# A change to a kernel

A Trainium2 kernel in raw Bass. Each change is traced through the code before it is run; then its result is given, and at the end why.

## The inputs

From the reference program:

~~~python
kernel_name = 'mk_macaron_d1_jaxref_r8_3f3598'
~~~

The reference program's inputs, by name, type and shape:

~~~text
L0_attn_x: float32 [2, 1024, 128]
L0_attn_q_w1: float32 [128, 128]
L0_attn_q_b1: float32 [128]
L0_attn_q_w2: float32 [128, 128]
L0_attn_q_b2: float32 [128]
L0_attn_k_w1: float32 [128, 128]
L0_attn_k_b1: float32 [128]
L0_attn_k_w2: float32 [128, 128]
L0_attn_k_b2: float32 [128]
L0_attn_v_w: float32 [128, 128]
L0_attn_v_b: float32 [128]
L0_attn_g_w: float32 [128, 128]
L0_attn_g_b: float32 [128]
L0_attn_p_w: float32 [128, 128]
L0_attn_p_b: float32 [128]
L0_ffn_cn_w1: float32 [128, 128]
L0_ffn_cn_b1: float32 [128]
L0_ffn_cn_w2: float32 [128, 64]
L0_ffn_cn_b2: float32 [64]
L0_ffn_cn_w3: float32 [64, 32]
L0_ffn_cn_b3: float32 [32]
L0_ffn_cn_w4: float32 [32, 1]
L0_ffn_cn_b4: float32 [1]
L0_ffn_gc_w1: float32 [128, 64]
L0_ffn_gc_b1: float32 [64]
L0_ffn_gc_w2: float32 [64, 32]
L0_ffn_gc_b2: float32 [32]
L0_ffn_gc_w3: float32 [32, 1]
L0_ffn_gc_b3: float32 [1]
L0_ffn_adaptive_range: float32 [1]
~~~

## The kernel

This version passes the check below. Parts that the changes do not touch are left out, as marked.

~~~python
import concourse.bass as bass
import concourse.mybir as mybir
from concourse.alu_op_type import AluOpType as ALU
from contextlib import ExitStack
B, N, D, H = 2, 1024, 128, 16
HD = D // H
SLOTS = B * N // D
T = N // SLOTS
GROUPS, GS = 4, SLOTS // 4
GW = GS * D
CYCLES = 3
ITEMS = CYCLES * GROUPS
SCALE = HD ** -0.5
EPS = 1e-5
EXP_TOP = 2.0 ** 60
BASE_COUPLING = 0.1
EARLY = dict(ident=(0, 128), w1=(128, 256), w1t=(256, 384), vec=(384, 400), sel=(400, 402))
NET = dict(w2=(0, 64), w3=(64, 128), w4=(128, 132), gc1=(132, 196), gc2=(196, 228), gc3=(228, 229))
ATT = dict(q1=(0, 128), k1=(128, 256), v=(256, 384), g=(384, 512), q2=(512, 640), k2=(640, 768),
           p=(768, 896), mask=(896, 1024), ones=(1024, 1152))
VEC = dict(b1=0, b2=1, b3=2, q1=3, k1=4, v=5, b4=6, gc1=7, gc2=8, gc3=9, range=10)
# ... lines 22 to 24 left out
def build(nc, x, early, net, att, rows, out):
    f32, bf16 = mybir.dt.float32, mybir.dt.bfloat16
    ACT = mybir.ActivationFunctionType
    scratch = nc.dram_tensor("x_mid_scratch", (B * N, D), f32).ap()
    with ExitStack() as ctx:
        def sb(name, shape, dt=f32):
            return ctx.enter_context(nc.sbuf_tensor(name, shape, dt))
        def sem(name):
            return ctx.enter_context(nc.semaphore(name))
# ... lines 34 to 37 left out
        def E(name):
            return early_sb[:, EARLY[name][0]:EARLY[name][1]]
        def W(name, parts=128):
            return net_sb[0:parts, NET[name][0]:NET[name][1]]
        def A(name):
            return att_sb[:, ATT[name][0]:ATT[name][1]]
        def vec(name, parts=128):
            at = EARLY["vec"][0] + VEC[name]
            return early_sb[0:parts, at:at + 1]
        ident = E("ident")
        derived = sb("derived", [128, 4])
        half_b4, half_gb3, range_07, range_03 = (derived[:, i:i + 1] for i in range(4))
        minus_half = sb("minus_half", [128, GS])
        ones_bf = sb("ones_bf", [128, 128], bf16)
        row_rest = sb("row_rest", [3, 4 * D])
        row_hi = sb("row_hi", [3, 4 * D], bf16)
        row_mid = sb("row_mid", [3, 4 * D], bf16)
        row_lo = sb("row_lo", [3, 4 * D], bf16)
        row_pick = sb("row_pick", [3, 4 * D])
        row_part = sb("row_part", [3, 4 * D])
        bias_rows = sb("bias_rows", [128, 4 * D], bf16)
        x_in = sb("x_in", [128, SLOTS, D])
        x_mid = sb("x_mid", [128, SLOTS, D])
        x_att = sb("x_att", [128, SLOTS, D])
        x_out = sb("x_out", [128, SLOTS, D])
        ln = sb("ln", [128, SLOTS, D])
        tln = sb("tln", [128, SLOTS, D])
# ... lines 65 to 79 stand in the diff
        h1q = sb("h1q", [128, B, SLOTS, T])
        h1k = sb("h1k", [128, B, SLOTS, T])
        vT = sb("vT", [128, B, SLOTS, T])
        gate = sb("gate", [128, SLOTS, D])
        qk = sb("qk", [128, 8, GS, D])
        am = sb("am", [128, B, D])
        ai = sb("ai", [128, B, D])
        zr = sb("zr", [128, B, D])
        zi = sb("zi", [128, B, D])
        mix = sb("mix", [128, B, D])
        og = sb("og", [128, H, SLOTS, HD])
        ogT = sb("ogT", [128, H, D])
        bank = [ctx.enter_context(nc.psum_tensor(f"bank{i}", [128, 512], f32)) for i in range(8)]
        trans_ps = bank[0:2]
        pq_ps = bank[2:4]
        l2_ps, l3_ps, l4_ps, gf_ps = bank[4:8]
        x_loaded = [sem(f"x_loaded{g}") for g in range(GROUPS)]
        early_loaded, net_loaded, att_loaded, rows_loaded = (
            sem(n) for n in ("early_loaded", "net_loaded", "att_loaded", "rows_loaded"))
# ... lines 99 to 108 stand in the diff
        proj1_done, proj1_read, qk_done, exp_done, clamp_done, log_done, soft_done = (
            sem(n) for n in ("proj1_done", "proj1_read", "qk_done", "exp_done", "clamp_done", "log_done",
                             "soft_done"))
        a_done, am_ready, zsum_done, mix_ready, mixed_done, og_ready, proj_done, x_att_ready = (
# ... lines 113 to 121 stand in the diff
            return 20 + hg
        LN_SRC = [x_in, x_mid, x_att]
        def group(t, g):
            return t[:, GS * g:GS * g + GS]
        block = ctx.enter_context(nc.Block())
        @block.sync
        def _(sp):
            x_v = x.rearrange("(p s) f -> p s f", p=128)
            for g in range(GROUPS):
                sp.dma_start(group(x_in, g), x_v[:, GS * g:GS * g + GS, :]).then_inc(x_loaded[g], 16)
            sp.dma_start(rows_sb[:, :], rows).then_inc(rows_loaded, 16)
            sp.dma_start(att_sb[:, :], att).then_inc(att_loaded, 16)
            s_v = scratch.rearrange("(p s) f -> p s f", p=128)
            for g in range(GROUPS):
                sp.wait_ge(x_mid_ready, g + 1)
                sp.dma_start(s_v[:, GS * g:GS * g + GS, :], group(x_mid, g)).then_inc(x_mid_stored, 16)
            sp.wait_ge(x_mid_stored, 16 * GROUPS)
            for b in range(B):
                sp.dma_start(x_att[T * b:T * b + T, :, :],
                             scratch[N * b:N * b + N, :].rearrange("(h t) f -> t h f", t=T)
                             ).then_inc(x_att_loaded, 16)
            for g in range(GROUPS):
                sp.wait_ge(x_out_ready, g + 1)
                for b in range(B):
                    dst = out[N * b + GS * T * g:N * b + GS * T * (g + 1), :].rearrange("(h t) f -> t h f", t=T)
                    sp.dma_start(dst, x_out[T * b:T * b + T, GS * g:GS * g + GS, :]).then_inc(out_stored, 16)
            sp.wait_ge(out_stored, 16 * GROUPS * B)
        @block.gpsimd
        def _(pool):
            steps = [0]
            def then(ins):
# ... lines 153 to 204 stand in the diff
            then(nc.gpsimd.tensor_copy(row_mid[:, :], row_rest[:, :]))
            then(nc.gpsimd.tensor_tensor(row_rest[:, :], row_rest[:, :], row_mid[:, :], ALU.subtract))
            then(nc.gpsimd.tensor_scalar(row_pick[:, :], row_hi[:, :], ident[0:3, 0:1], 0.0, ALU.mult, ALU.add))
            then(nc.gpsimd.tensor_scalar(row_part[:, :], row_mid[:, :], ident[0:3, 1:2], 0.0, ALU.mult, ALU.add))
            then(nc.gpsimd.tensor_tensor(row_pick[:, :], row_pick[:, :], row_part[:, :], ALU.add))
            then(nc.gpsimd.tensor_scalar(row_part[:, :], row_rest[:, :], ident[0:3, 2:3], 0.0, ALU.mult, ALU.add))
            nc.gpsimd.tensor_tensor(bias_rows[0:3, :], row_pick[:, :], row_part[:, :],
# ... lines 212 to 225 stand in the diff
            act.dma_start(net_sb[:, :], net).then_inc(net_loaded, 16)
            nc.scalar.preload_act_table_set("gelu_and_others")
            def take_transposed(use, dst, func=ACT.Identity, bias=0.0):
                act.wait_ge(trans_done, use + 1)
                nc.scalar.activation(dst, trans_ps[use % 2][:, :], func, bias=bias).then_inc(trans_read, 1)
            def gelu1(f, s):
                n = ITEMS * f + s
                if n >= 2:
                    act.wait_ge(l2_done, n - 1)
                take_transposed(use_pre(f, s), h1[:, n % 2], ACT.Gelu, vec("b1"))
            def gelu2(f, s):
                n = ITEMS * f + s
                act.wait_ge(l2_done, n + 1)
                if n >= 2:
                    act.wait_ge(l3_done, n - 1)
                nc.scalar.activation(h2[:, n % 2], l2_ps[:, 0:GW // 2], ACT.Gelu,
                                     bias=vec("b2")).then_inc(gelu2_done, 1)
            def gelu3(f, s):
                n = ITEMS * f + s
                act.wait_ge(l3_done, n + 1)
                if n >= 2:
                    act.wait_ge(l4_done, n - 1)
                nc.scalar.activation(h3[:, n % 2], l3_ps[:, 0:GW // 4], ACT.Gelu,
                                     bias=vec("b3")).then_inc(gelu3_done, 1)
            def tanh(f, s):
                n = ITEMS * f + s
# ... lines 252 to 264 stand in the diff
                else:
# ... lines 266 to 294 stand in the diff
            for g in range(GROUPS):
                take_transposed(use_ln_att(g), lnT[:, GW * g:GW * g + GW])
                for i, (dst, bias) in enumerate(((h1q, vec("q1")), (h1k, vec("k1")), (vT, vec("v")), (gate, 0.0))):
                    act.wait_ge(proj1_done, 4 * g + i + 1)
                    if i == 3:
                        d, src = group(dst, g).rearrange("p s e -> p (s e)"), bank[2 + i][:, :]
                    else:
                        d = dst[:, :, GS * g:GS * g + GS, :].rearrange("p b s t -> p s b t")
                        src = bank[2 + i][:, :].rearrange("p (s b t) -> p s b t", s=GS, b=B)
                    nc.scalar.activation(d, src, ACT.Gelu, bias=bias).then_inc(proj1_read, 1)
            nc.scalar.preload_act_table_set("natural_log_exp_and_others")
            for n in range(8 + 2):
# ... lines 307 to 310 left out
                if n >= 2:
                    act.wait_ge(clamp_done, n - 1)
                    e = qk[:, n - 2].rearrange("p s e -> p (s e)")
                    nc.scalar.activation(e, e, ACT.Ln, bias=1.0).then_inc(log_done, 1)
            nc.scalar.preload_act_table_set("gelu_and_others")
            for hg in range(GROUPS):
                take_transposed(use_og(hg), group(ogT, hg).rearrange("p h e -> p (h e)"))
            ffn(1)
        @block.vector
        def _(dve):
            steps = [0]
            def then(ins):
                steps[0] += 1
                ins.then_inc(dve_step, 1)
                dve.wait_ge(dve_step, steps[0])
            def bn_stats(n):
                layer, g = divmod(n, GROUPS)
                if layer == 0:
                    dve.wait_ge(x_loaded[g], 16)
                else:
                    dve.wait_ge((x_mid_ready, x_att_ready)[layer - 1], g + 1)
# ... lines 332 to 402 stand in the diff
                    update(f, s)
            bn_stats(0)
            bn_stats(1)
            for g in range(GROUPS):
# ... lines 407 to 422 stand in the diff
            def mix_second(b):
                dve.wait_ge(zsum_done, b + 1)
                nc.vector.tensor_scalar(zr[:, b], bank[6 + b][:, D:2 * D], float(D), None, ALU.add)
                dve.wait_ge(am_ready, b + 1)
                then(nc.vector.tensor_tensor(ai[:, b], am[:, b], ident, ALU.add))
                then(nc.vector.reciprocal(zi[:, b], zr[:, b]))
                nc.vector.tensor_tensor(mix[:, b], ai[:, b], zi[:, b], ALU.mult).then_inc(mix_ready, 1)
            dve.wait_ge(att_loaded, 16)
            for n in range(8 + 3):
                if n >= 3:
                    dve.wait_ge(log_done, n - 2)
                    e = qk[:, n - 3].rearrange("p s e -> p (s e)")
# ... lines 435 to 442 left out
                    mix_second(0)
            mix_first(1)
            mix_second(1)
            for g in range(GROUPS):
                dve.wait_ge(mixed_done, g + 1)
                nc.vector.tensor_tensor(og[:, :, GS * g:GS * g + GS, :].rearrange("p h j n -> p j h n"),
                                        bank[2 + g][:, :].rearrange("p (j h n) -> p j h n", j=GS, h=H),
                                        group(gate, g).rearrange("p j (h n) -> p j h n", h=H),
                                        ALU.mult).then_inc(og_ready, 1)
            dve.wait_ge(x_att_loaded, 16 * B)
            for hg in range(GROUPS):
                dve.wait_ge(proj_done, hg + 1)
# ... lines 455 to 467 stand in the diff
        @block.tensor
        def _(pe):
            def transpose_group(use, tiles):
                if use >= 2:
                    pe.wait_ge(trans_read, use - 1)
                for j, tile in enumerate(tiles):
                    last = nc.tensor.transpose(trans_ps[use % 2][:, D * j:D * j + D], tile, ident)
                last.then_inc(trans_done, 1)
            def transpose_ln(layer, g, use):
                pe.wait_ge(ln_ready, GROUPS * layer + g + 1)
# ... lines 478 to 486 stand in the diff
                                                early_sb[:, EARLY["w1"][0]:EARLY["w1t"][1]],
                                                start=True, stop=True)
                    last.then_inc(pq_done, 1)
# ... lines 490 to 497 stand in the diff
                    tiles = [pre[:, GS * g + j] for j in range(GS)]
                transpose_group(use_pre(f, s), tiles)
            def layer2(f, s):
                n = ITEMS * f + s
                pe.wait_ge(trans_read, use_pre(f, s) + 1)
                if n:
                    pe.wait_ge(gelu2_done, n)
                if n == ITEMS:
                    pe.wait_ge(x_att_ready, 3)
                for half in range(2):
                    last = nc.tensor.matmul(l2_ps[64 * half:64 * half + 64, 0:GW // 2], W("w2"),
                                            h1[:, n % 2, GW // 2 * half:GW // 2 * (half + 1)],
                                            start=True, stop=True)
                last.then_inc(l2_done, 1)
            def layer3(f, s):
                n = ITEMS * f + s
                pe.wait_ge(gelu2_done, n + 1)
                if n:
                    pe.wait_ge(gelu3_done, n)
                if n == ITEMS:
                    pe.wait_ge(x_att_ready, 4)
                for half in range(2):
                    last = nc.tensor.matmul(l3_ps[64 * half:64 * half + 64, 0:D], W("w3"),
                                            h2[:, n % 2, D * half:D * half + D], start=True, stop=True)
                last.then_inc(l3_done, 1)
            def layer4(f, s):
                n = ITEMS * f + s
                pe.wait_ge(gelu3_done, n + 1)
                if n:
                    pe.wait_ge(tanh_done, n)
# ... lines 528 to 569 stand in the diff
                                 start=True, stop=False, skip_group_check=True)
                for j, tile in enumerate(tiles):
                    last = nc.tensor.matmul(dst[:, D * j:D * j + D], tile, weights, start=False,
                                            stop=(j == GS - 1), skip_group_check=True)
                return last
            pe.wait_ge(early_loaded, 16)
            pe.wait_ge(net_loaded, 16)
            pe.wait_ge(signs_ready, 2)
            ffn(0)
            pe.wait_ge(gelu2_done, ITEMS)
            pe.wait_ge(gelu3_done, ITEMS)
            pe.wait_ge(att_loaded, 16)
            pe.wait_ge(bias_rows_ready, 1)
            for g in range(GROUPS):
                transpose_ln(1, g, use_ln_att(g))
                pe.wait_ge(trans_read, use_ln_att(g) + 1)
                for i, name in enumerate(("q1", "k1", "v")):
                    if g:
                        pe.wait_ge(proj1_read, 4 * (g - 1) + i + 1)
                    nc.tensor.matmul(bank[2 + i][:, :], A(name), lnT[:, GW * g:GW * g + GW],
# ... lines 590 to 592 left out
                biased(bank[5], "g", [lnT[:, D * (GS * g + j):D * (GS * g + j + 1)] for j in range(GS)],
                       A("g")).then_inc(proj1_done, 1)
            def softplus_inputs(i):
                b, u = divmod(i, 2)
                for x_, (h, row) in enumerate(((h1q, "q2"), (h1k, "k2"))):
# ... lines 598 to 604 left out
                    biased(bank[2 + n % 4], row, tiles, A(row)).then_inc(qk_done, 1)
            def product_qk(i):
                b, u = divmod(i, 2)
                pe.wait_ge(soft_done, 2 * i + 2)
                if i == 0:
                    pe.wait_ge(tanh_done, ITEMS)
                for j in range(GS):
                    last = nc.tensor.matmul(bank[6 + b][:, 0:D], qk[:, 2 * i + 1, j], qk[:, 2 * i, j],
                                            start=(u == 0 and j == 0), stop=(u == 1 and j == GS - 1))
                if u == 1:
                    last.then_inc(a_done, 1)
            def z_sum(b):
                pe.wait_ge(am_ready, b + 1)
                nc.tensor.matmul(bank[6 + b][:, D:2 * D], A("ones"), am[:, b], start=True,
                                 stop=True).then_inc(zsum_done, 1)
            softplus_inputs(0)
            softplus_inputs(1)
            product_qk(0)
            softplus_inputs(2)
            product_qk(1)
            softplus_inputs(3)
            z_sum(0)
            product_qk(2)
            product_qk(3)
# ... lines 629 to 643 stand in the diff
            ffn(1)
def kernel(**inputs):
    import numpy as np
    import concourse.bacc as bacc
    from concourse import mybir as mb
    from concourse.bass_utils import run_bass_kernel_spmd
    a = {k.replace("L0_", "", 1): np.asarray(v) for k, v in inputs.items()}
    early = np.zeros((128, width(EARLY)), np.float32)
    net = np.zeros((128, width(NET)), np.float32)
    att = np.zeros((128, width(ATT)), np.float32)
    def put(dst, table, name, value, row=0, col=0):
        c = table[name][0] + col
        dst[row:row + value.shape[0], c:c + value.shape[1]] = value
# ... lines 657 to 660 left out
    for b in range(B):
        early[T * b:T * b + T, EARLY["sel"][0] + b] = 1.0 / N
    columns = dict(b1=(a["ffn_cn_b1"], 1), b2=(a["ffn_cn_b2"], 2), b3=(a["ffn_cn_b3"], 4),
                   q1=(a["attn_q_b1"], 1), k1=(a["attn_k_b1"], 1), v=(a["attn_v_b"], 1), b4=(a["ffn_cn_b4"], 128),
                   gc1=(a["ffn_gc_b1"], 1), gc2=(a["ffn_gc_b2"], 1), gc3=(a["ffn_gc_b3"], 128),
                   range=(a["ffn_adaptive_range"], 128))
    for name, (value, times) in columns.items():
        v = np.tile(value, times)
        early[0:v.shape[0], EARLY["vec"][0] + VEC[name]] = v
# ... lines 670 to 681 left out
    arrays = dict(x=np.ascontiguousarray(a["attn_x"].reshape(B * N, D)), early=early, net=net, att=att,
# ... lines 683 to 686 left out
    out = nc.dram_tensor("out_x", (B * N, D), mb.dt.float32, kind="ExternalOutput").ap()
    build(nc, *args, out)
    r = run_bass_kernel_spmd(nc, [{f"in_{k}": v for k, v in arrays.items()}], core_ids=[0])
    return r.results[0]["out_x"].reshape(B, N, D)
~~~

## The check

Each version is built for the chip and then run in the instruction-level simulator with its race detector on. The run must end, and the outputs must be finite and agree with the reference within bounds. A version can fail by a data race, a semaphore race, a deadlock, NaN or inf, wrong values, a read of memory that it has not written, or a refusal by the build. The simulator fills memory that was never written with NaN and refuses most reads of bytes that still belong to an earlier tile.

## Change 1, to the kernel above

~~~diff
--- before.py
+++ after.py
@@ -65,15 +65,16 @@
         lnT = sb("lnT", [128, SLOTS * D])
         pq = sb("pq", [128, SLOTS, 2, D])
         pre = sb("pre", [128, SLOTS, D])
-        ln_sum = sb("ln_sum", [128, GROUPS, D])
-        sum_half = sb("sum_half", [128, GROUPS, 2, D])
+        rot = sb("rot", [128, SLOTS, D])
+        token_sum = sb("token_sum", [128, 2, GROUPS, B])
         stats = sb("stats", [128, 3 * GROUPS, GS, 6])
-        small = sb("small", [128, 3 * GROUPS, 9, GS])
+        moments = sb("moments", [128, 3 * GROUPS, GS, 2])
+        small = sb("small", [128, 3 * GROUPS, 4, GS])
         h1 = sb("h1", [128, 2, GW])
         h2 = sb("h2", [128, 2, GW // 2])
         h3 = sb("h3", [128, 2, GW // 4])
         tf = sb("tf", [128, 2 * ITEMS, GS])
-        coef = sb("coef", [128, 2 * GROUPS, 12, GS])
+        coef = sb("coef", [128, 2 * GROUPS, 16, GS])
         gf = sb("gf", [128, 2, 8])
         g2x = sb("g2x", [32, 2, 128])
         alpha = sb("alpha", [128, 2])
@@ -99,10 +100,12 @@
         x_mid_stored, x_att_loaded, out_stored = (sem(n) for n in ("x_mid_stored", "x_att_loaded", "out_stored"))
         consts_ready, signs_ready, bias_rows_ready, pool_step, dve_step = (
             sem(n) for n in ("consts_ready", "signs_ready", "bias_rows_ready", "pool_step", "dve_step"))
-        stats_ready, rstd_ready, ln_ready, tln_ready, ln_sum_ready = (
-            sem(n) for n in ("stats_ready", "rstd_ready", "ln_ready", "tln_ready", "ln_sum_ready"))
-        trans_done, trans_read, pq_done, pq_lo_read, pq_hi_read = (
-            sem(n) for n in ("trans_done", "trans_read", "pq_done", "pq_lo_read", "pq_hi_read"))
+        stats_ready, moments_ready, rstd_ready, ln_ready, tln_ready = (
+            sem(n) for n in ("stats_ready", "moments_ready", "rstd_ready", "ln_ready", "tln_ready"))
+        trans_done, trans_read, pq_done, pq_read = (
+            sem(n) for n in ("trans_done", "trans_read", "pq_done", "pq_read"))
+        coupling_ready, rot_ready, finish_coef_ready, twisted_ready = (
+            sem(n) for n in ("coupling_ready", "rot_ready", "finish_coef_ready", "twisted_ready"))
         pre_ready, l2_done, gelu2_done, l3_done, gelu3_done, l4_done, tanh_done = (
             sem(n) for n in ("pre_ready", "l2_done", "gelu2_done", "l3_done", "gelu3_done", "l4_done", "tanh_done"))
         gf_pe, gf_act, x_mid_ready, x_out_ready = (sem(n) for n in ("gf_pe", "gf_act", "x_mid_ready", "x_out_ready"))
@@ -113,9 +116,9 @@
             sem(n) for n in ("a_done", "am_ready", "zsum_done", "mix_ready", "mixed_done", "og_ready",
                              "proj_done", "x_att_ready"))
         def use_ln(f, g):
-            return 24 * f + 2 * g
+            return 24 * f + (0, 1, 3, 5)[g]
         def use_pre(f, s):
-            return 24 * f + (2 * s + 1 if s < GROUPS else GROUPS + s)
+            return 24 * f + ((2, 4, 6, 7)[s] if s < GROUPS else GROUPS + s)
         def use_ln_att(g):
             return 16 + g
         def use_og(hg):
@@ -153,52 +156,55 @@
                 steps[0] += 1
                 ins.then_inc(pool_step, 1)
                 pool.wait_ge(pool_step, steps[0])
-            def rstd(n):
-                st, o = stats[:, n], small[:, n]
-                pool.wait_ge(stats_ready, n + 1)
-                both = o[:, 0:2].rearrange("p k s -> p s k")
-                then(nc.gpsimd.tensor_tensor(both, st[:, :, 1:3], st[:, :, 4:6], ALU.add))
-                then(nc.gpsimd.tensor_tensor(o[:, 2], st[:, :, 1], st[:, :, 4], ALU.subtract))
-                then(nc.gpsimd.tensor_tensor(o[:, 3], o[:, 2], o[:, 2], ALU.mult))
-                then(nc.gpsimd.tensor_scalar(o[:, 4], o[:, 1], 4.0 / D, 4.0 * EPS, ALU.mult, ALU.add))
-                then(nc.gpsimd.tensor_tensor(o[:, 5], o[:, 4], o[:, 3], ALU.add))
-                then(nc.gpsimd.tensor_tensor(o[:, 6], o[:, 5], minus_half[:, :], ALU.pow))
-                then(nc.gpsimd.tensor_tensor(o[:, 8], o[:, 6], o[:, 0], ALU.mult))
-                nc.gpsimd.tensor_tensor(o[:, 7], o[:, 6], o[:, 6], ALU.add).then_inc(rstd_ready, 1)
-            def sum_slots(f, g):
-                pool.wait_ge(ln_ready, 8 * f + g + 1)
-                src = group(ln, g)
-                then(nc.gpsimd.tensor_tensor(sum_half[:, g], src[:, 0:2], src[:, 2:4], ALU.add))
-                nc.gpsimd.tensor_tensor(ln_sum[:, g], sum_half[:, g, 0], sum_half[:, g, 1],
-                                        ALU.add).then_inc(ln_sum_ready, 1)
-            def twist(f, g):
-                src = group(ln, g).rearrange("p s (q e) -> p s q e", q=4)
-                dst = group(tln, g).rearrange("p s (q e) -> p s q e", q=4)
-                nc.gpsimd.tensor_copy(dst[:, :, 0], src[:, :, 2])
-                nc.gpsimd.tensor_copy(dst[:, :, 3], src[:, :, 1])
-                nc.gpsimd.tensor_scalar(dst[:, :, 1], src[:, :, 3], -1.0, 0.0, ALU.mult, ALU.add)
-                nc.gpsimd.tensor_scalar(dst[:, :, 2], src[:, :, 0], -1.0, 0.0, ALU.mult, ALU.add
-                                        ).then_inc(tln_ready, 1)
+            def rstd(n, apply):
+                mv, o = moments[:, n], small[:, n]
+                pool.wait_ge(moments_ready, n + 1)
+                nc.gpsimd.tensor_scalar(o[:, 0], mv[:, :, 0], -1.0, 0.0, ALU.mult, ALU.add)
+                then(nc.gpsimd.tensor_scalar(o[:, 1], mv[:, :, 1], 1.0, EPS, ALU.mult, ALU.add))
+                then(nc.gpsimd.tensor_tensor(o[:, 2], o[:, 1], minus_half[:, :], ALU.pow))
+                ins = nc.gpsimd.tensor_tensor(o[:, 3], o[:, 2], o[:, 0], ALU.mult)
+                ins.then_inc(rstd_ready, 1)
+                if apply:
+                    pool.wait_ge(rstd_ready, n + 1)
+                    layer, g = divmod(n, GROUPS)
+                    for j in range(GS):
+                        last = nc.gpsimd.tensor_scalar(ln[:, GS * g + j], LN_SRC[layer][:, GS * g + j],
+                                                       o[:, 2, j:j + 1], o[:, 3, j:j + 1], ALU.mult, ALU.add)
+                    last.then_inc(ln_ready, 1)
+            def rotate(f, g):
+                pool.wait_ge(coupling_ready, ITEMS * f + g + 1)
+                for j in range(GS):
+                    at = GS * g + j
+                    last = nc.gpsimd.tensor_scalar(rot[:, at], pq[:, at, 0], coef[:, GROUPS * f + g, 0, j:j + 1],
+                                                   -1.0, ALU.mult, ALU.mult)
+                then(last)
+                nc.gpsimd.tensor_tensor(group(rot, g), group(rot, g), group(pq, g)[:, :, 1],
+                                        ALU.add).then_inc(rot_ready, 1)
+            def scale_twisted(f, g):
+                pool.wait_ge(tln_ready, GROUPS * f + g + 1)
+                pool.wait_ge(finish_coef_ready, GROUPS * f + g + 1)
+                for j in range(GS):
+                    t = tln[:, GS * g + j]
+                    last = nc.gpsimd.tensor_scalar(t, t, coef[:, GROUPS * f + g, 12, j:j + 1], 0.0,
+                                                   ALU.mult, ALU.add)
+                last.then_inc(twisted_ready, 1)
             nc.gpsimd.memset(minus_half[:, :], -0.5)
             nc.gpsimd.memset(ones_bf[:, :], 1.0)
             then(nc.gpsimd.memset(bias_rows[:, :], 0.0))
+            rstd(0, apply=False)
             pool.wait_ge(early_loaded, 16)
+            pool.wait_ge(rstd_ready, 1)
             for p in (0, 96):
                 m = early_sb[p:p + 32, EARLY["w1t"][0]:EARLY["w1t"][1]]
                 ins = nc.gpsimd.tensor_scalar(m, m, -1.0, 0.0, ALU.mult, ALU.add)
                 ins.then_inc(signs_ready, 1)
             pool.wait_ge(signs_ready, 2)
-            rstd(0)
             nc.gpsimd.tensor_scalar(half_b4, vec("b4"), 0.5, 0.0, ALU.mult, ALU.add)
             nc.gpsimd.tensor_scalar(half_gb3, vec("gc3"), 0.5, 0.0, ALU.mult, ALU.add)
             nc.gpsimd.tensor_scalar(range_07, vec("range"), 0.7, 0.0, ALU.mult, ALU.add)
             nc.gpsimd.tensor_scalar(range_03, vec("range"), 0.3, 0.0, ALU.mult, ALU.add).then_inc(consts_ready, 1)
             for g in range(1, GROUPS):
-                rstd(g)
-                sum_slots(0, g - 1)
-            sum_slots(0, GROUPS - 1)
-            for g in range(GROUPS):
-                twist(0, g)
+                rstd(g, apply=False)
             pool.wait_ge(rows_loaded, 16)
             then(nc.gpsimd.tensor_copy(row_hi[:, :], rows_sb[:, :]))
             then(nc.gpsimd.tensor_tensor(row_rest[:, :], rows_sb[:, :], row_hi[:, :], ALU.subtract))
@@ -212,14 +218,18 @@
                                     ALU.add).then_inc(bias_rows_ready, 1)
             pool.wait_ge(bias_rows_ready, 1)
             for g in range(GROUPS):
-                rstd(GROUPS + g)
-            rstd(2 * GROUPS)
-            for g in range(1, GROUPS):
-                rstd(2 * GROUPS + g)
-                sum_slots(1, g - 1)
-            sum_slots(1, GROUPS - 1)
-            for g in range(GROUPS):
-                twist(1, g)
+                rotate(0, g)
+            for g in range(GROUPS):
+                scale_twisted(0, g)
+                if g >= 1:
+                    rstd(GROUPS + g - 1, apply=True)
+            rstd(2 * GROUPS - 1, apply=True)
+            for g in range(GROUPS):
+                rstd(2 * GROUPS + g, apply=True)
+            for g in range(GROUPS):
+                rotate(1, g)
+            for g in range(GROUPS):
+                scale_twisted(1, g)
         @block.scalar
         def _(act):
             act.dma_start(early_sb[:, :], early).then_inc(early_loaded, 16)
@@ -252,13 +262,31 @@
                 act.wait_ge(l4_done, n + 1)
                 nc.scalar.activation(tf[:, n], l4_ps[:, 0:GS], ACT.Tanh, bias=half_b4, scale=0.5
                                      ).then_inc(tanh_done, 1)
+            def take_ln(f, g):
+                act.wait_ge(trans_done, use_ln(f, g) + 1)
+                for b in range(B):
+                    src = trans_ps[use_ln(f, g) % 2][:, :].rearrange("p (s b t) -> p b s t", s=GS, b=B)[:, b]
+                    dst = lnT[:, GW * g:GW * g + GW].rearrange("p (s b t) -> p b s t", s=GS, b=B)[:, b]
+                    last = nc.scalar.activation(dst, src, ACT.Identity, accum_out=token_sum[:, f, g, b:b + 1])
+                last.then_inc(trans_read, 1)
+            def take_pq(f, g):
+                for half in range(2):
+                    act.wait_ge(pq_done, 2 * (GROUPS * f + g) + half + 1)
+                    at = GS * g + 2 * half
+                    nc.scalar.activation(pq[:, at:at + 2].rearrange("p s k e -> p (s k e)"), pq_ps[half][:, :],
+                                         ACT.Identity).then_inc(pq_read, 1)
+            def twist(f, g):
+                src = group(ln, g).rearrange("p s (q e) -> p s q e", q=4)
+                dst = group(tln, g).rearrange("p s (q e) -> p s q e", q=4)
+                nc.scalar.activation(dst[:, :, 0:4:3], src[:, :, 2:0:-1], ACT.Identity)
+                nc.scalar.activation(dst[:, :, 1:3], src[:, :, 3::-3], ACT.Identity,
+                                     scale=-1.0).then_inc(tln_ready, 1)
             def context_step(f, k):
-                act.wait_ge(gf_pe, 4 * f + k + 1)
+                act.wait_ge(gf_pe, 3 * f + k + 1)
                 if k == 0:
-                    ins = nc.scalar.activation(gf[:, f, 0:2], gf_ps[:, 0:2], ACT.Identity)
+                    ins = nc.scalar.activation(gf[0:64, f, 2:4], gf_ps[0:64, 8:10], ACT.Gelu, bias=vec("gc1", 64),
+                                               scale=1.0 / N)
                 elif k == 1:
-                    ins = nc.scalar.activation(gf[0:64, f, 2:4], gf_ps[0:64, 8:10], ACT.Gelu, bias=vec("gc1", 64))
-                elif k == 2:
                     wide = gf_ps[0:32, 16:18].unsqueeze(2).to_broadcast([32, B, T])
                     ins = nc.scalar.activation(g2x[:, f, :].rearrange("p (b t) -> p b t", b=B), wide, ACT.Gelu,
                                                bias=vec("gc2", 32))
@@ -266,29 +294,28 @@
                     ins = nc.scalar.activation(gf[:, f, 6:7], gf_ps[:, 24:25], ACT.Tanh, bias=half_gb3, scale=0.5)
                 ins.then_inc(gf_act, 1)
             def ffn(f):
-                for s in range(ITEMS + 3):
-                    context = s == GROUPS
-                    if context:
+                take_ln(f, 0)
+                for k in range(ITEMS + 4):
+                    if k + 1 < GROUPS:
+                        take_ln(f, k + 1)
+                    if k == GROUPS - 1:
                         context_step(f, 0)
-                    if s >= 3:
-                        tanh(f, s - 3)
-                    if context:
+                    if k < GROUPS:
+                        take_pq(f, k)
+                    if k == GROUPS - 1:
                         context_step(f, 1)
-                    if 2 <= s < ITEMS + 2:
-                        gelu3(f, s - 2)
-                    if context:
+                    if k == GROUPS:
                         context_step(f, 2)
-                    if 1 <= s < ITEMS + 1:
-                        gelu2(f, s - 1)
-                    if context:
-                        context_step(f, 3)
-                    if s < GROUPS:
-                        take_transposed(use_ln(f, s), lnT[:, GW * s:GW * s + GW])
-                        act.wait_ge(pq_done, 2 * (GROUPS * f + s) + 2)
-                        nc.scalar.activation(pq[:, GS * s + 2:GS * s + 4].rearrange("p s k e -> p (s k e)"),
-                                             pq_ps[1][:, :], ACT.Identity).then_inc(pq_hi_read, 1)
-                    if s < ITEMS:
-                        gelu1(f, s)
+                    if 1 <= k < ITEMS + 1:
+                        gelu1(f, k - 1)
+                    if k >= 4:
+                        tanh(f, k - 4)
+                    if 3 <= k < ITEMS + 3:
+                        gelu3(f, k - 3)
+                    if 2 <= k < ITEMS + 2:
+                        gelu2(f, k - 2)
+                    if ITEMS - GROUPS <= k < ITEMS:
+                        twist(f, k - (ITEMS - GROUPS))
             act.wait_ge(early_loaded, 16)
             act.wait_ge(consts_ready, 1)
             ffn(0)
@@ -332,71 +359,65 @@
                 for j in range(GS):
                     last = nc.vector.bn_stats(stats[:, n, j], LN_SRC[layer][:, GS * g + j])
                 last.then_inc(stats_ready, 1)
-            def normalise(n):
-                layer, g = divmod(n, GROUPS)
-                dve.wait_ge(rstd_ready, n + 1)
-                for j in range(GS):
-                    last = nc.vector.tensor_scalar(ln[:, GS * g + j], LN_SRC[layer][:, GS * g + j],
-                                                   small[:, n, 7, j:j + 1], small[:, n, 8, j:j + 1],
-                                                   ALU.mult, ALU.subtract)
+                dve.wait_ge(stats_ready, n + 1)
+                for j in range(GS):
+                    last = nc.vector.bn_aggr(moments[:, n, j], stats[:, n, j])
+                last.then_inc(moments_ready, 1)
+            def normalise(g):
+                dve.wait_ge(rstd_ready, g + 1)
+                for j in range(GS):
+                    last = nc.vector.tensor_scalar(ln[:, GS * g + j], x_in[:, GS * g + j],
+                                                   small[:, g, 2, j:j + 1], small[:, g, 3, j:j + 1],
+                                                   ALU.mult, ALU.add)
                 last.then_inc(ln_ready, 1)
-            def take_pq(f, g):
-                dve.wait_ge(pq_done, 2 * (GROUPS * f + g) + 1)
-                nc.vector.tensor_copy(pq[:, GS * g:GS * g + 2].rearrange("p s k e -> p (s k e)"),
-                                      pq_ps[0][:, :]).then_inc(pq_lo_read, 1)
             def cf(f, g, a, b=None):
                 c = coef[:, GROUPS * f + g]
                 return c[:, a] if b is None else c[:, a:b]
-            def coupling(f, s, row):
+            def coupling(f, s):
                 n = ITEMS * f + s
                 dve.wait_ge(tanh_done, n + 1)
-                then(nc.vector.tensor_scalar(cf(f, s % GROUPS, row), tf[:, n], range_03, alpha[:, f:f + 1],
-                                             ALU.mult, ALU.add))
+                nc.vector.tensor_scalar(cf(f, s % GROUPS, s // GROUPS), tf[:, n], range_03, alpha[:, f:f + 1],
+                                        ALU.mult, ALU.add).then_inc(coupling_ready, 1)
+                dve.wait_ge(coupling_ready, n + 1)
             def update(f, s):
                 cycle, g = divmod(s, GROUPS)
-                if cycle == 1:
-                    coupling(f, s - GROUPS, 0)
-                    for j in range(GS):
-                        at = GS * g + j
-                        last = nc.vector.scalar_tensor_tensor(
-                            pre[:, at], pq[:, at, 1], cf(f, g, 0)[:, j:j + 1], pq[:, at, 0], ALU.mult, ALU.add)
-                else:
-                    coupling(f, s - GROUPS, 1)
-                    nc.vector.tensor_tensor(cf(f, g, 2), cf(f, g, 0), cf(f, g, 1), ALU.mult)
+                coupling(f, s - GROUPS)
+                if cycle == 2:
+                    dve.wait_ge(rot_ready, GROUPS * f + g + 1)
+                for j in range(GS):
+                    at = GS * g + j
+                    if cycle == 1:
+                        turn, base = pq[:, at, 1], pq[:, at, 0]
+                    else:
+                        turn, base = rot[:, at], pre[:, at]
+                    last = nc.vector.scalar_tensor_tensor(
+                        pre[:, at], turn, cf(f, g, cycle - 1)[:, j:j + 1], base, ALU.mult, ALU.add)
+                last.then_inc(pre_ready, 1)
+                if cycle == 2:
+                    nc.vector.tensor_tensor(cf(f, g, 3), cf(f, g, 0), cf(f, g, 1), ALU.mult)
                     then(nc.vector.tensor_tensor(cf(f, g, 4), cf(f, g, 0), cf(f, g, 1), ALU.add))
-                    then(nc.vector.tensor_scalar(cf(f, g, 3), cf(f, g, 2), -1.0, 1.0, ALU.mult, ALU.add))
-                    for j in range(GS):
-                        at = GS * g + j
-                        last = nc.vector.tensor_scalar(pre[:, at], pq[:, at, 0], cf(f, g, 3)[:, j:j + 1], None,
-                                                       ALU.mult)
-                    then(last)
-                    for j in range(GS):
-                        at = GS * g + j
-                        last = nc.vector.scalar_tensor_tensor(
-                            pre[:, at], pq[:, at, 1], cf(f, g, 4)[:, j:j + 1], pre[:, at], ALU.mult, ALU.add)
-                last.then_inc(pre_ready, 1)
+                    for row, src, by, plus in ((5, 3, -0.5, 0.5), (8, 3, -0.5, 0.5), (6, 4, 0.5, 0.0),
+                                               (7, 4, -0.5, 0.0)):
+                        nc.vector.tensor_scalar(cf(f, g, row), cf(f, g, src), by, plus, ALU.mult, ALU.add)
             def finish(f, g):
                 src, dst = ((x_in, x_mid), (x_att, x_out))[f]
-                nc.vector.tensor_scalar(cf(f, g, 5, 7), cf(f, g, 3, 5), 0.5, None, ALU.mult)
-                coupling(f, 2 * GROUPS + g, 7)
-                nc.vector.tensor_tensor(cf(f, g, 8), cf(f, g, 6), cf(f, g, 7), ALU.mult)
-                then(nc.vector.tensor_tensor(cf(f, g, 9), cf(f, g, 5), cf(f, g, 7), ALU.mult))
-                nc.vector.tensor_tensor(cf(f, g, 10), cf(f, g, 5), cf(f, g, 8), ALU.subtract)
-                then(nc.vector.tensor_tensor(cf(f, g, 11), cf(f, g, 6), cf(f, g, 9), ALU.add))
+                coupling(f, 2 * GROUPS + g)
+                c3 = cf(f, g, 2).unsqueeze(1).to_broadcast([128, 2, GS])
+                then(nc.vector.tensor_tensor(cf(f, g, 9, 11), cf(f, g, 7, 9), c3, ALU.mult))
+                nc.vector.tensor_tensor(cf(f, g, 11, 13), cf(f, g, 5, 7), cf(f, g, 9, 11),
+                                        ALU.add).then_inc(finish_coef_ready, 1)
+                dve.wait_ge(finish_coef_ready, GROUPS * f + g + 1)
                 for j in range(GS):
                     at = GS * g + j
                     last = nc.vector.scalar_tensor_tensor(
-                        dst[:, at], ln[:, at], cf(f, g, 10)[:, j:j + 1], src[:, at], ALU.mult, ALU.add)
+                        dst[:, at], ln[:, at], cf(f, g, 11)[:, j:j + 1], src[:, at], ALU.mult, ALU.add)
                 then(last)
-                dve.wait_ge(tln_ready, GROUPS * f + g + 1)
-                for j in range(GS):
-                    at = GS * g + j
-                    last = nc.vector.scalar_tensor_tensor(
-                        dst[:, at], tln[:, at], cf(f, g, 11)[:, j:j + 1], dst[:, at], ALU.mult, ALU.add)
-                last.then_inc((x_mid_ready, x_out_ready)[f], 1)
+                dve.wait_ge(twisted_ready, GROUPS * f + g + 1)
+                nc.vector.tensor_tensor(group(dst, g), group(dst, g), group(tln, g),
+                                        ALU.add).then_inc((x_mid_ready, x_out_ready)[f], 1)
             def ffn_cycles(f):
                 dve.wait_ge(consts_ready, 1)
-                dve.wait_ge(gf_act, 4 * f + 4)
+                dve.wait_ge(gf_act, 3 * f + 3)
                 then(nc.vector.tensor_scalar(alpha[:, f:f + 1], gf[:, f, 6:7], range_07, BASE_COUPLING,
                                              ALU.mult, ALU.add))
                 for s in range(GROUPS, ITEMS):
@@ -407,16 +428,10 @@
                 normalise(g)
                 if g + 2 < GROUPS:
                     bn_stats(g + 2)
-                if g >= 1:
-                    take_pq(0, g - 1)
-            take_pq(0, GROUPS - 1)
             ffn_cycles(0)
             for g in range(GROUPS):
                 finish(0, g)
                 bn_stats(GROUPS + g)
-                if g >= 1:
-                    normalise(GROUPS + g - 1)
-            normalise(2 * GROUPS - 1)
             def mix_first(b):
                 dve.wait_ge(a_done, b + 1)
                 nc.vector.tensor_tensor(am[:, b], bank[6 + b][:, 0:D], A("mask"), ALU.mult).then_inc(am_ready, 1)
@@ -455,13 +470,6 @@
                 r = group(x_att, hg).rearrange("p h e -> p (h e)")
                 nc.vector.tensor_tensor(r, bank[2 + hg][:, :], r, ALU.add).then_inc(x_att_ready, 1)
                 bn_stats(2 * GROUPS + hg)
-                if hg >= 1:
-                    normalise(2 * GROUPS + hg - 1)
-                if hg >= 2:
-                    take_pq(1, hg - 2)
-            normalise(3 * GROUPS - 1)
-            take_pq(1, GROUPS - 2)
-            take_pq(1, GROUPS - 1)
             ffn_cycles(1)
             for g in range(GROUPS):
                 finish(1, g)
@@ -478,9 +486,9 @@
                 transpose_group(use, [ln[:, GS * g + j] for j in range(GS)])
             def products_pq(f, g):
                 pe.wait_ge(trans_read, use_ln(f, g) + 1)
-                for half, read in ((0, pq_lo_read), (1, pq_hi_read)):
+                for half in range(2):
                     if f or g:
-                        pe.wait_ge(read, GROUPS * f + g)
+                        pe.wait_ge(pq_read, 2 * (GROUPS * f + g) + half - 1)
                     for j in range(2):
                         at = D * (GS * g + 2 * half + j)
                         last = nc.tensor.matmul(pq_ps[half][:, 2 * D * j:2 * D * (j + 1)], lnT[:, at:at + D],
@@ -490,8 +498,7 @@
             def transpose_pre(f, s):
                 cycle, g = divmod(s, GROUPS)
                 if cycle == 0:
-                    pe.wait_ge(pq_lo_read, GROUPS * f + g + 1)
-                    pe.wait_ge(pq_hi_read, GROUPS * f + g + 1)
+                    pe.wait_ge(pq_read, 2 * (GROUPS * f + g) + 2)
                     tiles = [pq[:, GS * g + j, 0] for j in range(GS)]
                 else:
                     pe.wait_ge(pre_ready, 2 * GROUPS * f + s - GROUPS + 1)
@@ -528,42 +535,39 @@
                 nc.tensor.matmul(l4_ps[:, 0:GS], h3[:, n % 2], W("w4"), start=True, stop=True).then_inc(l4_done, 1)
             def context_step(f, k):
                 if k == 0:
+                    pe.wait_ge(trans_read, use_ln(f, GROUPS - 1) + 1)
                     for g in range(GROUPS):
-                        pe.wait_ge(ln_sum_ready, GROUPS * f + g + 1)
-                        ins = nc.tensor.matmul(gf_ps[:, 0:2], ln_sum[:, g], E("sel"),
+                        ins = nc.tensor.matmul(gf_ps[0:64, 8:10], W("gc1"), token_sum[:, f, g],
                                                start=(g == 0), stop=(g == GROUPS - 1))
                 else:
-                    pe.wait_ge(gf_act, 4 * f + k)
+                    pe.wait_ge(gf_act, 3 * f + k)
                     if k == 1:
-                        ins = nc.tensor.matmul(gf_ps[0:64, 8:10], W("gc1"), gf[:, f, 0:2], start=True, stop=True)
-                    elif k == 2:
                         ins = nc.tensor.matmul(gf_ps[0:32, 16:18], W("gc2", 64), gf[0:64, f, 2:4],
                                                start=True, stop=True)
                     else:
                         ins = nc.tensor.matmul(gf_ps[:, 24:25], g2x[:, f], W("gc3", 32), start=True, stop=True)
                 ins.then_inc(gf_pe, 1)
             def ffn(f):
-                for s in range(ITEMS + 3):
-                    context = s == GROUPS
-                    if context:
+                transpose_ln(2 * f, 0, use_ln(f, 0))
+                for k in range(ITEMS + 4):
+                    if k + 1 < GROUPS:
+                        transpose_ln(2 * f, k + 1, use_ln(f, k + 1))
+                    if k == GROUPS - 1:
                         context_step(f, 0)
-                    if s >= 3:
-                        layer4(f, s - 3)
-                    if context:
+                    if k < GROUPS:
+                        products_pq(f, k)
+                    if k == GROUPS - 1:
                         context_step(f, 1)
-                    if 2 <= s < ITEMS + 2:
-                        layer3(f, s - 2)
-                    if context:
+                    if k == GROUPS:
                         context_step(f, 2)
-                    if 1 <= s < ITEMS + 1:
-                        layer2(f, s - 1)
-                    if context:
-                        context_step(f, 3)
-                    if s < GROUPS:
-                        transpose_ln(2 * f, s, use_ln(f, s))
-                        products_pq(f, s)
-                    if s < ITEMS:
-                        transpose_pre(f, s)
+                    if 1 <= k < ITEMS + 1:
+                        transpose_pre(f, k - 1)
+                    if k >= 4:
+                        layer4(f, k - 4)
+                    if 3 <= k < ITEMS + 3:
+                        layer3(f, k - 3)
+                    if 2 <= k < ITEMS + 2:
+                        layer2(f, k - 2)
             def biased(dst, row, tiles, weights):
                 bias = bias_rows[:, D * ROWS[row]:D * ROWS[row] + D].unsqueeze(1).to_broadcast([128, GS, D])
                 nc.tensor.matmul(dst[:, :].rearrange("p (j e) -> p j e", j=GS), ones_bf[:, :], bias,
@@ -629,15 +633,19 @@
             z_sum(1)
             for g in range(GROUPS):
                 pe.wait_ge(soft_done, 4 + g + 1)
-                for b in range(B):
-                    pe.wait_ge(mix_ready, b + 1)
-                    for j in range(GS):
+                pe.wait_ge(mix_ready, B)
+                for j in range(GS):
+                    for b in range(B):
                         last = nc.tensor.matmul(bank[2 + g][T * b:T * b + T, D * j:D * j + D],
                                                 vT[:, b, GS * g + j, :], mix[:, b], start=True, stop=True)
                 last.then_inc(mixed_done, 1)
             pe.wait_ge(og_ready, GROUPS)
+            def transpose_og(hg):
+                transpose_group(use_og(hg), [og[:, GS * hg + j].rearrange("p j n -> p (j n)") for j in range(GS)])
+            transpose_og(0)
             for hg in range(GROUPS):
-                transpose_group(use_og(hg), [og[:, GS * hg + j].rearrange("p j n -> p (j n)") for j in range(GS)])
+                if hg + 1 < GROUPS:
+                    transpose_og(hg + 1)
                 pe.wait_ge(trans_read, use_og(hg) + 1)
                 biased(bank[2 + hg], "p", [ogT[:, GS * hg + j] for j in range(GS)], A("p")).then_inc(proj_done, 1)
             pe.wait_ge(x_att_ready, 2)
~~~

### Trace

**Step 1. Hunks in order.**
- Buffers: `ln_sum` and `sum_half` go; `rot`, `token_sum` and `moments` arrive; `small` drops to 4 rows; `coef` grows to 16.
- Semaphores: `pq_lo_read`/`pq_hi_read` merge into `pq_read`; `ln_sum_ready` goes; `moments_ready`, `coupling_ready`, `rot_ready`, `finish_coef_ready` and `twisted_ready` are new.
- `use_ln` becomes 0,1,3,5; `use_pre` becomes 2,4,6,7, then 8..15.
- Pool: new `rstd` with `apply`, plus `rotate` and `scale_twisted`.
- ACT: `take_ln` with `accum_out`, `take_pq`, `twist`, three context steps, new `ffn` order.
- DVE: `bn_aggr`, new update and finish algebra, no `take_pq`.
- PE: merged `pq_read` waits, context from `token_sum`, new `ffn` order, mix loop swapped, `transpose_og` one ahead.

**Step 2. Space.** Added: 8192 (`rot`) + 64 + 384 + 512. Removed: 2048 + 4096 + 960. Net +2048 bytes per partition. The listed tensors come to roughly 190,000 bytes against about 208 KiB, so the margin is wide.

**Step 3. Transpose numbering.** PE issues use 0, use 1, then at k=1 `transpose_ln(…, 2)` as use 3 before `transpose_pre(…, 0)` as use 2. Does the inversion break counts?
- Use 3 waits `trans_read >= 2`: use 1, same bank, has been read. It raises `trans_done` to 3. Use 2 waits 1 and raises it to 4.
- ACT at k=1: `take_ln(2)` waits 4, reads bank 1, `trans_read`=3. `gelu1(0)` waits only 3, though its data is the fourth completion; ACT has already passed 4. `trans_read`=4.
- PE at k=2: use 5 waits 4. Use 4 waits 3, while bank 0 was freed by the fourth read; the earlier wait for 4 covers it. `trans_done`=6; `take_ln(3)` waits 6, then `gelu1(1)`; `trans_read`=6.
- PE at k=3: `context_step(0)` waits 6, which covers use 6 in bank 0, whose own wait is only 5. Use 7 waits 6, and bank 1 was freed by read 5.

From use 6 on, issue order equals numbering. In f=1 all shift by 24 (16+4+4 uses), so the same cover holds.

**Step 4. `layer2` waits.** `layer2(0)` waits `trans_read >= 3`, but `gelu1(0)` is read 4. Could h1 be read early? It is issued at k=2 after `transpose_ln(3)`, which waited for 4. `layer2(1)` waits 5 and needs 6; `context_step(0)` at k=3 waited for 6. Both are closed by those earlier waits in PE's stream.

**Step 5. Deadlock in `ffn`.** At k=1, PE's pq waits are 1 and 2, met by `take_pq(0)` at ACT k=0. At k=3 they are 5 and 6, met at ACT k=2. ACT's `context_step(0)` needs `gf_pe` 1, which PE posts before products 3. PE `context_step(1)` needs `gf_act` 1; ACT posts it before `take_pq(3)`.

At k=5, `transpose_pre(4)` needs `pre_ready` 1, hence `tanh(0)`, done at ACT k=4, and `gf_act` 3, also k=4. At k=9, `transpose_pre(8)` needs `tanh(4)` (k=8) and `rot_ready` 1, which needs only coupling 0. Layers 2, 3 and 4 read Gelu results from the preceding ACT trip. At k=15 only `layer4(11)` and `tanh(11)` remain. No cycle is found.

**Step 6. pq banks.** Before group n, half 0 waits 2n-1 and half 1 waits 2n, exactly the prior read of each bank; f=1, g=0 gives 7 and 8. The attention use of banks 2 and 3 is covered by `pe.wait_ge(x_att_ready, 2)`; banks 4 and 5 by the waits for 3 and 4.

**Step 7. Context.** `token_sum[:, f, g]` is [128,2]; columns are laid out s, b, t since p = 64b + t. The sum is scaled by `1.0 / N` before the bias, matching the old `sel`. `trans_read >= 6` covers `take_ln(3)`, which is read 5. Does `accum_out` overwrite? The Trainium skill's activation-table page says the results are added along the free dim into the accumulator that is then output; it does not describe adding to the destination's old contents. The four matmuls form one group in bank 7 with no other open group, so `start` clears nothing live. Each later step waits for ACT's read.

**Step 8. Normalisation.** `bn_aggr` gives mean and variance; row 0 = -mean, row 2 = (var+eps)^-0.5, row 3 = their product, applied with `ALU.add`. Row 0 is unwaited but precedes the waited rows on Pool. All are per-partition operations, so each Q7 core consumes what it wrote; the Pool-as-no-barrier warning concerns partitions of another core. DVE waits `stats_ready` before aggregating.

Could Pool overwrite ln too early? `rstd(4+g, apply)` waits `moments_ready` 5+g, posted after `finish(0,g)`, which read ln and waited `twisted_ready`, behind ACT's `tln_ready`. `ln_ready` counts run 1..4 from DVE, then 5..12 from Pool, ordered by that chain.

**Step 9. Algebra.** `rot` = pq1 - c1·pq0. Cycle 2: pre = pq0 + c1·pq1 + c2·rot = (1-c1c2)pq0 + (c1+c2)pq1, as before. With a = rows 5 and 8, b = row 6, -b = row 7: rows 9,10 = -b·c3, a·c3; rows 11,12 = a-b·c3, b+a·c3, the former rows 10,11. Rows 5..8 are unwaited when issued, but the later `coupling_ready` wait in `finish` follows them on strict-FIFO DVE; rows 9,10 have `then`, and rows 11,12 `finish_coef_ready`.

**Step 10. Update hazards.** In-place `pre` at s=8 follows tanh 4, which descends from PE's transpose of that tile. Pool reads pq after coupling g, descending from PE's wait on `pq_read`. `rot` is protected by `then(last)` before its in-place add.

**Step 11. Twist.** `2:0:-1` gives blocks 2,1 into 0,3; `3::-3` gives 3,0 into 1,2 with scale -1. The values match the old copies. Is a negative step legal? The Trainium skill's VectorE page accepts step -1 for a mode, and its weight-load text allows negative steps; for ACT's outer dim it does not say. The pattern has partition plus three dims, which fits. Builder slicing remains a small risk.

**Step 12. Pool/DVE tail.** Pool runs scale 0, scale 1, rstd 4, scale 2, rstd 5, scale 3, rstd 6, then 7. DVE's `finish(1)` needs only scale 1, ahead of rstd 4. `x_mid` gets its first half under `then(last)`, then adds tln after `twisted_ready`. No cycle.

**Step 13. Mix and og.** Each output is a single start/stop matmul, so interleaving b accumulates nothing. `mix_ready >= 2` is reached without PE's later work. `transpose_og(1)` is use 21 and waits 20; use 22 waits 21; ACT takes them in order.

**Step 14. Weighing.** No fault was found. The riskiest new access is `gelu1(0)` and `layer2(0)` under inverted numbering, closed by `take_ln(2)` waiting for 4 and use 5 waiting for `trans_read` 4. Remaining doubt lies in negative slices and `accum_out`. The forecast is a pass.

Verdict before the run: it passes the check (chance of passing: 84 in 100).

### Result

The version passed the check.

## Why change 1 passed

A near version failed with a data race:

~~~text
RaceCondition: Serialization hazard (Pool instruction with Q7 core 6 reading SBUF partitions 96-111 then Pool instruction with Q7 core 0 reading SBUF partitions 96-111): the earlier instruction is Pool instruction #12 and engine Pool is only synchronized with Pool instructions through #11 when the current instruction issues; two Q7 cores both reading, or both writing, the same 16 SBUF partitions at the same time can corrupt data and hang the Pool engine (seen on trn2 hardware). Make the Pool engine wait for the earlier instruction's completion before it issues the current one.
Earlier instruction:
[cut]
~~~

From that version to this one:

~~~diff
--- before.py
+++ after.py
@@ -194,4 +194,5 @@
             rstd(0, apply=False)
             pool.wait_ge(early_loaded, 16)
+            pool.wait_ge(rstd_ready, 1)
             for p in (0, 96):
                 m = early_sb[p:p + 32, EARLY["w1t"][0]:EARLY["w1t"][1]]
~~~

The place most easily broken is the sign flip on Pool. `rstd(0, apply=False)` now precedes it and ends in an unwaited `tensor_tensor(o[:, 3], ...)`, signalled only by `rstd_ready`. That instruction starts at partition 0 over 128 partitions, so Q7 core 6 serves 96-111. The flip's second pass uses `early_sb[p:p + 32, ...]` with p = 96. Cores count from the operand's start partition, so there core 0 serves 96-111.

`pool.wait_ge(rstd_ready, 1)` makes Pool wait for that last `rstd(0)` instruction first.

The near version lacks exactly this line. Its message names core 6, then core 0, both reading 96-111, with synchronization only through #11. The pair is the `o[:, 3]` product and the p = 96 flip: no other Pool operand printed starts at partition 96, and between the `then(...)` around the pow and that flip only the product reaches partitions 96-111. `then(...)` around the pow explains why everything up to the preceding instruction was synchronized. `pool.wait_ge(early_loaded, 16)` waits for a DMA and orders no Pool instruction.

The deciding rule, two Q7 cores both reading or both writing the same 16 partitions, comes from the message; the skill's GPSIMD page supplies only that consecutive Pool instructions are no barrier between cores. Before the change the flip preceded every `rstd`, and `then(...)` had waited for the last memset. After the flip, `pool.wait_ge(signs_ready, 2)` still separates it from later work starting at partition 0.

The trace in hindsight. The forecast was right, but no step examined the sign flip at p = 96 or the added `pool.wait_ge(rstd_ready, 1)`. Step 8 came nearest, citing the Pool no-barrier warning, yet looked only inside `rstd`, where operands start at partition 0.

Step 5 is false in "which needs only coupling 0": `rotate(0, 0)` also stands behind `pool.wait_ge(rows_loaded, 16)`, the bias-row work and `rstd` 1 to 3 in Pool's stream. None of these depends on the later FFN trips, so its finding of no cycle stands.

Steps 3 and 4 correctly recounted the inverted transpose uses. The pass settles Step 11's doubt about negative slices for the build and simulator, and Step 7's about `accum_out` in simulation; no chip run is shown.

To carry over. When Pool work is moved before an instruction whose operand starts at another partition, map the Q7 cores from each operand's start and find a wait on the last earlier Pool instruction's completion.
